# A change to a kernel

A Trainium2 kernel in raw Bass. Each change is traced through the code before it is run; then its result is given, and at the end why.

## The inputs

From the reference program:

~~~python
kernel_name = 'mk_seq_postln_d1_jaxref_r8_2b4ec6'
~~~

The reference program's inputs, by name, type and shape:

~~~text
L0_attn_hidden_states: float32 [8, 1024, 128]
L0_attn_q_w: float32 [1024, 128]
L0_attn_k_w: float32 [256, 128]
L0_attn_v_w: float32 [256, 128]
L0_attn_o_w: float32 [128, 1024]
L0_attn_dw_r: float32 [128, 1, 7]
L0_attn_pw_r: float32 [128, 128]
L0_attn_dw_i: float32 [128, 1, 7]
L0_attn_pw_i: float32 [128, 128]
L0_attn_gate_w: float32 [128, 128]
L0_attn_alpha_raw: float32 [1]
L0_ffn_centroid: float32 [8, 128]
L0_ffn_Wg: float32 [8, 128, 342]
L0_ffn_bg: float32 [8, 342]
L0_ffn_W1: float32 [8, 128, 342]
L0_ffn_b1: float32 [8, 342]
L0_ffn_W2: float32 [8, 342, 128]
L0_ffn_b2: float32 [8, 128]
~~~

## The kernel

This version passes the check below. Parts that the changes do not touch are left out, as marked.

~~~python
from contextlib import ExitStack
import numpy as np
import concourse.bass as bass
from concourse import mybir
P = 128
B, SEQ, D = 8, 1024, 128
C = 64
NC = SEQ // C
FR, FI = C // 2 + 1, C // 2
LOW = 4
HR, HI = FR - LOW, FI - LOW
KS = 7
NH, NKV, HD = 16, 4, 64
NHP = NH // 2
TB = SEQ // P
NT = B * TB
LT = NC * LOW
E, HF, TOPK = 8, 342, 2
HG = HF // 3
NPAIR = E * (E - 1) // 2
EPS = 1e-5
ROW = 144
RD = D + E
UNITS = TOPK * NT + NPAIR - 1
ITER = (UNITS + 1) // 2
SETTLE = ITER - NT
UPAD = 2 * ITER
WE = 4 * HF + 6 * D
W2 = 4 * HF
F32 = mybir.dt.float32
F32R = mybir.dt.float32r
BF16 = mybir.dt.bfloat16
U32 = mybir.dt.uint32
I32 = mybir.dt.int32
ALU = mybir.AluOpType
ACT = mybir.ActivationFunctionType
AX = mybir.AxisListType.X
BIG = 3.0e38
MAGIC = 0x5F3759DF
def pair_order():
    out = []
    for a in range(E - 1):
        rest = list(range(a + 1, E))
        out += [(a, b) for b in (rest if a % 2 == 0 else rest[::-1])]
    return out
# ... lines 46 to 75 left out
def resident_constants():
# ... lines 77 to 84 left out
    parts["rev"] = np.tile(E - np.arange(E), (P, 1))
    parts["iota"] = np.tile(np.arange(P), (P, 1))
    parts["unit"] = np.tile(np.arange(UPAD), (P, 1))
# ... lines 88 to 90 left out
    parts["ev"] = np.tile(np.arange(E), (P, 1))
    return parts
def packed(parts):
    cols, at = {}, 0
    for k, v in parts.items():
        cols[k] = (at, at + v.shape[1])
        at += v.shape[1]
    return np.concatenate(list(parts.values()), axis=1).astype(np.float32), cols
def program(nc, x, qw, kw, vw, ow, dwr, pwr, dwi, pwi, gw, alpha, cent, Wg, bg, W1, b1, W2, b2, cst1, cst2, out):
    c1, c2 = packed(constants())[1], packed(resident_constants())[1]
    n1, n2 = cst1.shape[1], cst2.shape[1]
    rows_dram = nc.dram_tensor("rows_dram", (NT * P, RD), F32).ap()
    rows_t = rows_dram.rearrange("(b j p) d -> b p j d", p=P, j=TB)
    x_t = x.rearrange("b (j p) d -> b p j d", p=P)
    ctx = ExitStack()
    with ctx:
        def sb(name, shape, dt=F32):
            return ctx.enter_context(nc.sbuf_tensor(name, shape, dt))
        ps = ctx.enter_context(nc.psum_tensor("ps", [P, 8, 512], F32))
        cr = sb("cr", [P, n2])
        ident = cr[:, c2["ident"][0]:c2["ident"][1]]
        wts = sb("wts", [P, E, WE], F32R)
        lg = sb("lg", [P, NT, E])
        sq = sb("sq", [P, NT])
        cn = sb("cn", [P, E])
        dist, eq, oh1, oh2 = (sb(k, [P, NT, E]) for k in ("dist", "eq", "oh1", "oh2"))
        m1, m2, km = (sb("r_" + k, [P, NT]) for k in ("m1", "m2", "km"))
        idx = sb("idx", [P, NT], U32)
        steptab = sb("steptab", [1, ITER, 8], I32)
        phase1(nc, locals())
        phase2(nc, locals())
def phase1(nc, g):
    ps, cr, ident, wts = (g[k] for k in ("ps", "cr", "ident", "wts"))
    lg, sq, cn, rows_t, x_t, c1 = (g[k] for k in ("lg", "sq", "cn", "rows_t", "x_t", "c1"))
    ctx = ExitStack()
    with ctx:
        def sb(name, shape, dt=F32):
            return ctx.enter_context(nc.sbuf_tensor(name, shape, dt))
        def sem(name):
            return ctx.enter_context(nc.semaphore(name))
# ... lines 131 to 149 left out
        XF = sb("XF", [P, NC, C])
        XR, XI = XF[:, :, 0:FR], XF[:, :, FR:C]
        XL = sb("XL", [P, 2, 2, LT])
        YR = sb("YR", [P, NC, HR])
        YI = sb("YI", [P, NC, HI])
        G = sb("G", [P, 2, TB, C])
        QB = sb("QB", [P, 2, NHP, 2, LT])
        kT = sb("kT", [P, NKV, 2, LT])
        VB = sb("VB", [P, 2, NKV, 2, HD])
# ... lines 159 to 166 left out
        PT = sb("PT", [P, 2, NKV, P])
        OT = sb("OT", [P, NKV, 2, 2, LT])
        VT = sb("VT", [P, TB, 2, C])
# ... lines 170 to 206 left out
        def steps(eng, step):
            step(0, True, False, False)
            step(1, True, True, False)
            step(2, True, True, True)
            with eng.Fori(3, B) as s_:
                step(s_, True, True, True)
            step(B, False, True, True)
            step(B + 1, False, False, True)
        block = ctx.enter_context(nc.Block())
        @block.sync
        def _(sp):
            sp.dma_start(qr, g["qw"].rearrange("(j p) d -> p j d", p=P)).then_inc(s["raw_in"], 16)
            for h in range(2):
                for a in range(2):
                    sp.dma_start(owr[:, :, h, a, :], g["ow"].rearrange("o (k a h e) -> a h o k e", k=NKV, a=2, h=2)[a, h])\
                      .then_inc(s["raw_in"], 16)
            sp.dma_start(kvr[:, 0:2, :], g["kw"].rearrange("(j p) d -> p j d", p=P)).then_inc(s["raw3_in"], 16)
            sp.dma_start(kvr[:, 2:4, :], g["vw"].rearrange("(j p) d -> p j d", p=P)).then_inc(s["raw3_in"], 16)
            sp.dma_start(kvr[:, 4, :], g["pwr"]).then_inc(s["raw3_in"], 16)
            sp.dma_start(kvr[:, 5, :], g["pwi"]).then_inc(s["raw3_in"], 16)
            sp.dma_start(kvr[:, 6, :], g["gw"]).then_inc(s["raw3_in"], 16)
            sp.dma_start(kvr[0:E, 7, :], g["cent"]).then_inc(s["raw3_in"], 16)
            def step(t, X, Y, T):
                if X:
                    sp.wait_ge(s["dft_done"], 2 * t)
                    sp.dma_start(xt[:, :, :], x_t[bass.ds(t, 1), :, :, :].rearrange("b p j d -> p (b j) d")).then_inc(s["x_in"], 16)
                    if Y:
                        sp.wait_ge(s["whi_done"], 2 * t)
                        sp.wait_ge(s["wlo_done"], 2 * t)
                    else:
                        sp.wait_ge(s["st_zero"], 1)
                    e = bass.ds(t, 1)
                    sp.dma_start(st[:, 0:HF], g["Wg"][e, :, :].rearrange("a d h -> d (a h)")).then_inc(s["w_in"], 16)
                    sp.dma_start(st[:, HF:2 * HF], g["W1"][e, :, :].rearrange("a d h -> d (a h)")).then_inc(s["w_in"], 16)
                    sp.dma_start(st2[0:HG, :, :], g["W2"][e, :, :].rearrange("a (k p) d -> p (a k) d", p=HG)).then_inc(s["w_in"], 16)
                    sp.dma_start(st2[HG:HG + 1, 0, :], g["b2"][e, :]).then_inc(s["w_in"], 16)
                    for w, a in enumerate((g["Wg"], g["W1"])):
                        last = a[e, D - 1:D, :].rearrange("a d h -> (a d) h").broadcast_to((P, HF))
                        sp.dma_start(stl[:, w * HF:(w + 1) * HF], last).then_inc(s["w_in"], 16)
                if T:
                    sp.wait_ge(s["x1_done"], TB * (t - 1))
                    sp.dma_start(rows_t[bass.ds(t - 2, 1), :, :, 0:D].rearrange("b p j d -> p (b j) d"), x1s[:, :, :]).then_inc(s["rows_out"], 16)
                if Y:
                    if T:
                        sp.wait_ge(s["x1_done"], TB * (t - 1))
                    sp.dma_start(xres[:, :, :], x_t[bass.ds(t - 1, 1), :, :, :].rearrange("b p j d -> p (b j) d")).then_inc(s["xres_in"], 16)
            steps(sp, step)
            sp.wait_ge(s["rows_out"], 16 * B)
        @block.tensor
        def _(pe):
            pe.wait_ge(s["const_in"], 32)
            pe.wait_ge(s["raw_in"], 80)
            for i, (a, r) in enumerate(preps):
                if i == 16:
                    pe.wait_ge(s["raw3_in"], 96)
                pe.transpose(ps[0:P, i // 4, i % 4 * P:i % 4 * P + r], a, ident[0:r, 0:r]).then_inc(s["prep_mm"], 1)
            pe.wait_ge(s["prep_cp"], 10)
            pe.wait_ge(s["prep_cst"], 4)
            pe.matmul(ps[:, 6, 0:E], ones[:, :], cT2[:, :], start=True, stop=True).then_inc(s["prep_mm"], 1)
            pe.wait_ge(s["prep_cp"], 11)
            def step(t, X, Y, T):
                def turned(h):
                    pe.wait_ge(s["x1t_ev"], 2 * (t - 2) + h)
                    for j in range(4):
                        mm = pe.transpose(ps[:, 7, j * P:(j + 1) * P], x1s[:, 4 * h + j, :], ident)
                    mm.then_inc(s["t_done"], 1)
# ... lines 273 to 297 left out
                if X:
                    pe.wait_ge(s["xl_done"], 4 * (t + 1))
                    if Y:
                        pe.wait_ge(s["sub_done"], 2 * t)
# ... lines 302 to 355 left out
                if X:
                    pe.matmul(ps[:, 6, P:P + NC], pwT[:, 2, :], XL[:, 0, 0, 0:LT:LOW], start=True, stop=True).then_inc(s["mean_done"], 1)
                if Y:
                    for h in range(2):
                        pe.wait_ge(s["vs_ev"], 2 * (t - 1) + h + 1)
                        pe.matmul(ps[:, 2 + h, :], inv, Vs[:, 4 * h:4 * h + 4, :].rearrange("p j d -> p (j d)"),
                                  start=True, stop=True).then_inc(s["z_done"], 1)
                if T:
                    if Y and X and isinstance(t, int):
# ... lines 365 to 371 left out
        def _(act):
            act.dma_start(cr[:, :], g["cst2"]).then_inc(s["const_in"], 16)
            act.dma_start(cs[:, :], g["cst1"]).then_inc(s["const_in"], 16)
            act.dma_start(dw[:, 0, :], g["dwr"].rearrange("d a k -> d (a k)")).then_inc(s["dw_in"], 16)
# ... lines 376 to 395 left out
            act.wait_ge(s["prep_mm"], 25)
            nc.scalar.activation(cn[:, :], ps[:, 6, 0:E], ACT.Copy).then_inc(s["prep_cp"], 1)
            def step(t, X, Y, T):
                def turned(h):
                    act.wait_ge(s["t_done"], 2 * (t - 2) + h + 1)
                    act.wait_ge(s["r_done"], t - 2)
                    nc.scalar.activation(x1T[:, 4 * h:4 * h + 4, :].rearrange("p j m -> p (j m)"), ps[:, 7, :], ACT.Copy).then_inc(s["x1t_ev"], 1)
# ... lines 403 to 446 left out
                if X:
                    act.wait_ge(s["wsub_done"], t + 1)
                    e = bass.ds(t, 1)
                    nc.scalar.activation(wts[:, e, 0:2 * HF].rearrange("p a h -> p (a h)"), st[:, 0:2 * HF], ACT.Copy).then_inc(s["whi_done"], 1)
                    nc.scalar.activation(wts[0:HG + 1, e, W2:WE].rearrange("p a (k w d) -> p (a k) w d", k=3, w=2)[:, :, 0, :], st2[:, :, :],
                                         ACT.Copy).then_inc(s["whi_done"], 1)
# ... lines 453 to 472 left out
                if X:
# ... lines 474 to 478 left out
                    nc.scalar.activation(gate[:, :], gtan[:, :], ACT.Copy, bias=0.5, scale=0.5).then_inc(s["gate_done"], 1)
                    act.wait_ge(s["xl_done"], 4 * (t + 1))
                    if Y:
                        act.wait_ge(s["al_done"], t)
# ... lines 483 to 487 left out
        def _(dve):
            v = nc.vector
            v.memset(st[:, 2 * HF:], 0.0).then_inc(s["st_zero"], 1)
            v.memset(ones[:, :], 1.0).then_inc(s["prep_cst"], 1)
            v.memset(cT[:, E:C], 0.0).then_inc(s["ct_zero"], 1)
# ... lines 493 to 504 left out
            def conv(t, i, first, taps):
                y, x, n, off = ((YR, XR, HR, LOW), (YI, XI, HI, LOW - 1))[i]
                for k in taps:
# ... lines 508 to 510 left out
                    if k == 0:
                        if not first:
                            dve.wait_ge(s["gelu_done"], 2 * t)
                        v.tensor_scalar(y[:, :, :], src, w, None, ALU.mult).then_inc(s["conv"], 1)
                    else:
                        dve.wait_ge(s["conv"], 14 * t + 7 * i + k)
# ... lines 517 to 521 left out
            def step(t, X, Y, T):
                if X:
# ... lines 524 to 528 left out
                    for d in range(2):
                        for i in range(2):
                            ins = v.tensor_copy(XL[:, i, d, :].rearrange("p (c f) -> p c f", f=LOW)[:, :, i:LOW],
                                                (XR, XI)[i][:, :, 0:LOW - i]).then_inc(s["xl_done"], 1)
                if X:
                    conv(t, 0, not Y, range(KS))
# ... lines 535 to 571 left out
                if Y:
# ... lines 573 to 589 left out
                    dve.wait_ge(s["mv_done"], TB * t)
                    v.tensor_scalar(vh[:, :], mv[:, :, 1], EPS, None, ALU.add).then_inc(s["seed_done"], 1)
                    dve.wait_ge(s["seed_done"], 4 * (t - 1) + 1)
                    v.tensor_scalar(ya[:, :].bitcast(I32), vh[:, :].bitcast(I32), 1, None, ALU.arith_shift_right).then_inc(s["seed_done"], 1)
                    dve.wait_ge(s["seed_done"], 4 * (t - 1) + 2)
                    v.tensor_scalar(y0[:, :].bitcast(I32), ya[:, :].bitcast(I32), -1, MAGIC, ALU.mult, ALU.add).then_inc(s["seed_done"], 1)
                    v.tensor_scalar(vh[:, :], vh[:, :], 0.5, None, ALU.mult).then_inc(s["seed_done"], 1)
                if T and not Y:
                    dve.wait_ge(s["lg_ev"], B - 1)
                    dve.wait_ge(s["sq_done"], B - 1)
                    links = [0]
                    def link(ins):
                        links[0] += 1
                        ins.then_inc(s["top_two"], 1)
                        dve.wait_ge(s["top_two"], links[0])
                    top_two(nc, g, 0, (B - 1) * TB, link)
                if T:
                    dve.wait_ge(s["r_done"], t - 1)
                    v.tensor_copy(lg[:, bass.ds((t - 2) * TB, TB), :], ps[:, 7, :].rearrange("p (j c) -> p j c", j=TB)[:, :, 0:E]).then_inc(s["lg_ev"], 1)
            steps(dve, step)
        @block.gpsimd
        def _(pool):
            v = nc.gpsimd
            v.memset(c0[:, :], 0.0)
            v.memset(c128[:, :], float(D))
            v.memset(c15[:, :], 1.5).then_inc(s["c15_done"], 1)
            pool.wait_ge(s["c15_done"], 1)
            def step(t, X, Y, T):
                if X:
                    pool.wait_ge(s["w_in"], 96 * (t + 1))
                    v.tensor_tensor(st[:, 0:2 * HF], st[:, 0:2 * HF], stl[:, :], ALU.subtract).then_inc(s["wsub_done"], 1)
                    pool.wait_ge(s["whi_done"], 2 * (t + 1))
                    e = bass.ds(t, 1)
                    v.tensor_tensor(wts[:, e, 2 * HF:4 * HF].rearrange("p a h -> p (a h)"), st[:, 0:2 * HF],
                                    wts[:, e, 0:2 * HF].rearrange("p a h -> p (a h)").bitcast(F32), ALU.subtract).then_inc(s["wlo_done"], 1)
                    w2 = wts[0:HG + 1, e, W2:WE].rearrange("p a (k w d) -> p (a k) w d", k=3, w=2)
                    v.tensor_tensor(w2[:, :, 1, :], st2[:, :, :], w2[:, :, 0, :].bitcast(F32), ALU.subtract).then_inc(s["wlo_done"], 1)
                    for i in range(2):
                        pool.wait_ge(s["rec_done"], 2 * t + i + 1)
                        if Y:
                            pool.wait_ge(s["pt_done"], 2 * t)
                        v.tensor_tensor(Pb[:, i, :, :], Sb[:, i, :, :], rs[:, i, :].unsqueeze(2).broadcast_to((P, NHP, LT)), ALU.mult).then_inc(s["pn_done"], 1)
                if Y:
                    pool.wait_ge(s["seed_done"], 4 * t)
                    for n in range(3):
                        v.tensor_tensor(ya[:, :], y0[:, :], y0[:, :], ALU.mult).then_inc(s["newton"], 1)
                        pool.wait_ge(s["newton"], 15 * (t - 1) + 4 * n + 1)
                        v.tensor_tensor(yb[:, :], ya[:, :], vh[:, :], ALU.mult).then_inc(s["newton"], 1)
                        pool.wait_ge(s["newton"], 15 * (t - 1) + 4 * n + 2)
                        v.tensor_tensor(yb[:, :], c15[:, :], yb[:, :], ALU.subtract).then_inc(s["newton"], 1)
                        pool.wait_ge(s["newton"], 15 * (t - 1) + 4 * n + 3)
                        ins = v.tensor_tensor(y0[:, :], y0[:, :], yb[:, :], ALU.mult).then_inc(s["newton"], 1)
                        pool.wait_ge(s["newton"], 15 * (t - 1) + 4 * n + 4)
                    v.tensor_tensor(ya[:, :], mv[:, :, 0], y0[:, :], ALU.mult).then_inc(s["newton"], 1)
                    pool.wait_ge(s["newton"], 15 * (t - 1) + 13)
                    v.tensor_tensor(nmr[:, :], c0[:, :], ya[:, :], ALU.subtract).then_inc(s["rstd_done"], 1)
                    pool.wait_ge(s["rstd_done"], t)
                    v.tensor_tensor(ya[:, :], y0[:, :], y0[:, :], ALU.mult).then_inc(s["newton"], 1)
                    v.tensor_tensor(yb[:, :], mv[:, :, 1], c128[:, :], ALU.mult).then_inc(s["newton"], 1)
                    pool.wait_ge(s["newton"], 15 * t)
                    v.tensor_tensor(sq[:, bass.ds((t - 1) * TB, TB)], ya[:, :], yb[:, :], ALU.mult).then_inc(s["sq_done"], 1)
            steps(pool, step)
def phase2(nc, g):
    route(nc, g)
    experts(nc, g)
def top_two(nc, g, lo, hi, link):
    v = nc.vector
    lg, sq, cn, dist, eq, oh1, oh2, m1, m2, km = (g[k] for k in ("lg", "sq", "cn", "dist", "eq", "oh1", "oh2", "m1", "m2", "km"))
    rev = g["cr"][:, g["c2"]["rev"][0]:g["c2"]["rev"][1]]
    def part(a):
        return a[:, lo:hi, :]
    def over_e(a):
        return a[:, lo:hi].unsqueeze(2).broadcast_to((P, hi - lo, E))
    def over_t(a):
        return a.unsqueeze(1).broadcast_to((P, hi - lo, E))
    link(v.tensor_tensor(part(dist), part(lg), over_t(cn[:, :]), ALU.add))
    link(v.tensor_tensor(part(dist), part(dist), over_e(sq), ALU.add))
    link(v.tensor_scalar(part(dist), part(dist), 1e-12, None, ALU.max))
    for m, oh in ((m1, oh1), (m2, oh2)):
        link(v.tensor_reduce(m[:, lo:hi], part(dist), AX, ALU.max))
        link(v.tensor_tensor(part(eq), part(dist), over_e(m), ALU.is_equal))
        link(v.tensor_tensor(part(eq), part(eq), over_t(rev), ALU.mult))
        link(v.tensor_reduce(km[:, lo:hi], part(eq), AX, ALU.max))
        link(v.tensor_tensor(part(oh), part(eq), over_e(km), ALU.is_equal))
        if m is m1:
            link(v.scalar_tensor_tensor(out=part(dist), in0=part(oh), scalar=-BIG, in1=part(dist), op0=ALU.mult, op1=ALU.add))
def route(nc, g):
    ps, cr, ident, c2, lg, sq, cn, rows_t, idx, steptab, wts = (g[k] for k in ("ps", "cr", "ident", "c2", "lg", "sq", "cn", "rows_t", "idx", "steptab", "wts"))
    order = pair_order()
    NP = len(order)
    QUARTER = NP * NT // 4
    assert NP * NT == 4 * QUARTER and QUARTER <= 512
    with ExitStack() as ctx:
        def sb(name, shape, dt=F32):
            return ctx.enter_context(nc.sbuf_tensor(name, shape, dt))
        def sem(name):
            return ctx.enter_context(nc.semaphore("rt_" + name))
        def con(name, rows=P):
            return cr[0:rows, c2[name][0]:c2[name][1]]
        dist, eq, oh1, oh2, m1, m2, km = (g[k] for k in ("dist", "eq", "oh1", "oh2", "m1", "m2", "km"))
        we = sb("we", [P, NT, E])
        s1, s2, df, ew, dn, w1, w2 = (sb("r_" + n, [P, NT]) for n in ("s1", "s2", "df", "ew", "dn", "w1", "w2"))
        maskT = sb("maskT", [P, E, NT], BF16)
        OH = sb("OH", [P, NP * NT], BF16)
# ... lines 694 to 715 left out
        ubase = sb("ubase", [NT, 1])
        uinc = sb("uinc", [NT, E])
        upos = sb("upos", [NT, E])
        uhot = sb("uhot", [NT, E, UPAD], BF16)
        ulhs = sb("ulhs", [NT, E, 3], BF16)
        onese = sb("onese", [NT, E])
        ut = sb("ut", [1, UPAD])
        parts = nc.dram_tensor("bias_parts", (2, E, 2 * HF), F32R).ap()
        braw = sb("braw", [E, 2 * HF])
        bhi = sb("bhi", [E, 2 * HF], F32R)
        blo = sb("blo", [E, 2 * HF], F32R)
        s_bin, s_bsplit, s_bout = (sem(n) for n in ("bias_in", "bias_split", "bias_out"))
        s_one, s_hi, s_hip, s_hit = (sem(n) for n in ("set", "high", "high_place", "high_tile"))
        s_d, s_w, s_oh, s_mm, s_hot, s_inv, s_pr, s_prc, s_nd, s_sq, s_ex, s_we, s_wd, s_df, s_u, s_tab = (
            sem(n) for n in ("chain", "w", "onehot", "ranks", "hot", "inverse", "present", "present_copy", "need", "sqrt", "exp",
                             "weights", "weights_out", "difference", "units", "table"))
        block = ctx.enter_context(nc.Block())
        @block.vector
        def _(dve):
            v = nc.vector
            n = [0]
            def link(ins):
                n[0] += 1
                ins.then_inc(s_d, 1)
                dve.wait_ge(s_d, n[0])
            def over_e(a):
                return a.unsqueeze(2).broadcast_to((P, NT, E))
            def over_t(a):
                return a.unsqueeze(1).broadcast_to((P, NT, E))
            v.tensor_copy(trimb[:, :], con("trim"))
            v.tensor_copy(iob[:, :], con("iota"))
            top_two(nc, g, (B - 1) * TB, NT, link)
            v.sem_inc(s_w, 1)
            link(v.tensor_tensor(maskT[:, :, :].rearrange("p e t -> p t e"), oh1[:, :, :], oh2[:, :, :], ALU.add))
            at = 0
# ... lines 751 to 802 left out
            for e in range(E):
                v.tensor_scalar(uhot[:, e, :], con("unit", NT), upos[:, e:e + 1], None, ALU.is_equal)
            v.tensor_copy(ulhs[:, :, 0], con("part", NT).broadcast_to((NT, E)))
            v.tensor_copy(ulhs[:, :, 1], con("ev", NT))
            v.tensor_scalar(ulhs[:, :, 2], con("ev", NT), -float(E), None, ALU.add).then_inc(s_u, 1)
            for c in range(4):
                part = slice(c * NT // 4, (c + 1) * NT // 4)
# ... lines 810 to 816 left out
            def fields(f):
                return steptab[:, :, f:f + 2]
            def unit(a):
                return a.rearrange("p (i u) -> p i u", u=2)
            uexp, uwt = unit(ps[0:1, 5, 0:UPAD]), unit(ps[0:1, 7, 0:UPAD])
            v.tensor_scalar(fields(0), unit(ut[:, :]), float(P), None, ALU.mult)
            v.tensor_scalar(fields(2), unit(ut[:, :]), float(ROW), None, ALU.mult)
            v.tensor_scalar(fields(6), uexp, float(WE), None, ALU.mult)
            link(v.tensor_scalar(ut[:, :], ut[:, :], float(ROW), float(D + E), ALU.mult, ALU.add))
            v.tensor_tensor(fields(4), uwt, unit(ut[:, :]), ALU.add)
            dve.wait_ge(s_inv, 1)
            link(v.tensor_copy(inv[:, :], ps[:, 0, 0:2 * NT]))
            link(v.scalar_tensor_tensor(out=idx[:, :], in0=inv[:, NT:], scalar=float(P), in1=inv[:, 0:NT], op0=ALU.mult, op1=ALU.add))
        @block.scalar
        def _(act):
            act.wait_ge(s_w, 1)
            nc.scalar.activation(s1[:, :], m1[:, :], ACT.Sqrt).then_inc(s_sq, 1)
            nc.scalar.activation(s2[:, :], m2[:, :], ACT.Sqrt).then_inc(s_sq, 1)
            act.wait_ge(s_df, 1)
            nc.scalar.activation(ew[:, :], df[:, :], ACT.Exp).then_inc(s_ex, 1)
            for c in range(4):
                part = slice(c * NT // 4, (c + 1) * NT // 4)
                act.wait_ge(s_hi, c + 1)
                nc.scalar.activation(hihot[:, part, 0, :], hieq[:, part, :], ACT.Copy, scale=con("part")).then_inc(s_hip, 1)
        @block.gpsimd
        def _(pool):
            v = nc.gpsimd
            v.memset(onesf[:, :], 1.0)
            v.memset(onesb[:, :], 1.0)
            v.memset(onese[:, :], 1.0)
            v.memset(zb[:, :], 0.0).then_inc(s_one, 1)
            pool.wait_ge(s_bin, 32)
            v.tensor_copy(bhi[:, :], braw[:, :]).then_inc(s_bsplit, 1)
            pool.wait_ge(s_bsplit, 1)
            v.tensor_tensor(blo[:, :], braw[:, :], bhi[:, :].bitcast(F32), ALU.subtract).then_inc(s_bsplit, 1)
            for k, part in enumerate((bhi, blo)):
                pool.wait_ge(s_bsplit, k + 1)
                pool.dma_start(parts[k], part[:, :]).then_inc(s_bout, 16)
            pool.wait_ge(s_bout, 32)
            for k in range(2):
                pool.dma_start(wts[D - 1:D, :, 2 * k * HF:2 * (k + 1) * HF], parts[k:k + 1]).then_inc(s_bout, 16)
            for c in range(4):
                part = slice(c * NT // 4, (c + 1) * NT // 4)
                pool.wait_ge(s_hi, c + 1)
                v.tensor_tensor(hihot[:, part, 1, :], hieq[:, part, :], con("iota")[:, part].unsqueeze(2).broadcast_to((P, NT // 4, NT)),
                                ALU.mult).then_inc(s_hit, 1)
            pool.wait_ge(s_bout, 64)
        @block.tensor
        def _(pe):
            pe.wait_ge(s_one, 1)
            pe.wait_ge(s_oh, 1)
            for w, b in ((trimb, 0), (onesb, 4)):
                for c in range(4):
                    mm = pe.matmul(ps[:, b + c, 0:QUARTER], w[:, :], OH[:, c * QUARTER:(c + 1) * QUARTER], start=True, stop=True)
                mm.then_inc(s_mm, 1)
            pe.wait_ge(s_pr, 1)
            pe.transpose(ps[0:NP, 4, 0:NT], pr[:, :], ident[0:NT, 0:NT]).then_inc(s_prc, 1)
            pe.wait_ge(s_nd, 1)
            pe.matmul(ps[0:NT, 5, 0:E], prT[:, :], con("inc", NP), start=True, stop=True).then_inc(s_prc, 1)
            pe.wait_ge(s_nd, 2)
            pe.matmul(ps[0:NT, 6, 0:E], con("tri", NT)[:, 0:NT], need[:, :], start=True, stop=True).then_inc(s_prc, 1)
            pe.wait_ge(s_u, 1)
            for f, b in enumerate((4, 5, 7)):
                for e in range(E):
                    mm = pe.matmul(ps[0:1, b, 0:UPAD], ulhs[:, e, f:f + 1], uhot[:, e, :], start=(e == 0), stop=(e == E - 1))
            mm.then_inc(s_tab, 1)
            pe.matmul(ps[:, 0, 0:2 * NT], zb[:, :], zb[:, :], start=True, stop=False)
            for c in range(4):
                pe.wait_ge(s_hot, c + 1)
                pe.wait_ge(s_hip, c + 1)
                pe.wait_ge(s_hit, c + 1)
                for t in range(c * NT // 4, (c + 1) * NT // 4):
                    pe.matmul(ps[:, 0, 0:2 * NT], lohot[:, t, :], hihot[:, t, :, :].rearrange("p b m -> p (b m)"), start=False, stop=False)
            pe.matmul(ps[:, 0, 0:2 * NT], zb[:, :], zb[:, :], start=False, stop=True).then_inc(s_inv, 1)
        @block.sync
        def _(sp):
            sp.dma_start(braw[:, 0:HF], g["bg"]).then_inc(s_bin, 16)
            sp.dma_start(braw[:, HF:], g["b1"]).then_inc(s_bin, 16)
            sp.wait_ge(s_we, 1)
            for b in range(B):
                sp.dma_start(rows_t[b][:, :, D:RD], we[:, b * TB:(b + 1) * TB, :]).then_inc(s_wd, 16)
            sp.wait_ge(s_wd, 16 * B)
def finish_groups():
    groups, k = [], 0
    while k < NT:
        n = 8 if k < NT - 16 else 4 if k < NT - 4 else 2
        groups.append((k, n))
        k += n
    return groups
def experts(nc, g):
    ps, cr, ident, idx, steptab, rows, out, wts = (g[k] for k in ("ps", "cr", "ident", "idx", "steptab", "rows_dram", "out", "wts"))
    out_rows = out.rearrange("b s d -> (b s) d")
    GAHEAD, TAHEAD = 4, 2
    GATS = 4
    DONE = SETTLE + 3
    groups = finish_groups()
    group_of = [b for b, (_, n) in enumerate(groups) for _ in range(n)]
    with ExitStack() as ctx:
        def sb(name, shape, dt=F32):
            return ctx.enter_context(nc.sbuf_tensor(name, shape, dt))
        xT = sb("xT", [P, NT * P])
        xs = sb("xs", [P, NT, ROW])
        xh = sb("xh", [P, 2, 2, P], F32R)
        xl = sb("xl", [P, 2, 2, P], F32R)
        sg = sb("sg", [P, 2, HF])
        h = sb("h", [P, 2, 2, HF])
        hh = sb("hh", [HG + 1, 2, 2, 3, P], F32R)
        hl = sb("hl", [HG + 1, 2, 2, 3, P], F32R)
        bn = sb("bn2", [P, 8, 6])
        mv = sb("mv2", [P, 2, 8, 2])
        nrm = sb("nrm", [P, 2, 8])
        y0 = sb("y02", [P, 2, 8])
        va, vh, ya, yb = (sb(k + "2", [P, 8]) for k in ("va", "vh", "ya", "yb"))
        s = {k: ctx.enter_context(nc.semaphore("e_" + k)) for k in (
            "prep", "gat0", "gat1", "gat2", "gat3", "scattered",
            "t_done", "xT_done", "xh_done", "xl_done", "g_done", "a_done", "sg_done", "h_done",
            "b_done", "hh_done", "hl_done", "c_done", "acc_done", "norm", "nrm_done", "ys_done")}
        gat = tuple(s["gat%d" % i] for i in range(GATS))
        wflat = wts[:, :, :].rearrange("p e w -> p (e w)")
        w2flat = wts[0:HG + 1, :, :].rearrange("p e w -> p (e w)")
        xsflat = xs[:, :, :].rearrange("p t w -> p (t w)")
        XTOP, WTOP, RTOP = (NT - 1) * P, (E - 1) * WE, (NT - 1) * ROW
        def offsets(engine, i, first, tops):
            why = "the table's values are offsets of tiles and experts that exist"
            vals = nc.values_load_multi_w_load_instructions(
                steptab[0:1, i, first:first + len(tops)], engines=(engine,),
                min_val=0, max_val=max(tops), skip_runtime_bounds_check_because=why)[1]
            return [nc.s_assert_within(x, 0, top, skip_runtime_bounds_check_because=why) for x, top in zip(vals, tops)]
        LAST = ITER + 1
        block = ctx.enter_context(nc.Block())
        @block.gpsimd
        def _(pool):
            v = nc.gpsimd
            v.memset(xs[:, 0, RD:ROW], 0.0).then_inc(s["prep"], 1)
            pool.wait_ge(s["prep"], 5)
            def gather(k):
                if k >= GATS:
                    pool.wait_ge(gat[k % GATS], 16 * (k // GATS))
                v.indirect_dma_start(xs[:, k, 0:RD], None, rows, bass.IndirectOffsetOnAxis(idx[:, k:k + 1], 0)).then_inc(gat[k % GATS], 16)
            def scatter(k):
                pool.wait_ge(s["ys_done"], k + 1)
                v.indirect_dma_start(out_rows, bass.IndirectOffsetOnAxis(idx[:, k:k + 1], 0), xs[:, k, 0:D], None).then_inc(s["scattered"], 16)
            sent = 0
            for t in range(-GAHEAD, LAST + 1):
                i = t + 1
                if 0 <= i < ITER:
                    off = offsets(mybir.EngineType.Pool, i, 0, [XTOP] * 2)
                    for u in range(2):
                        pool.wait_ge(s["xh_done"], 2 * i + u + 1)
                        v.tensor_tensor(xl[0:D - 1, i % 2, u, :], xT[0:D - 1, bass.ds(off[u], P)],
                                        xh[0:D - 1, i % 2, u, :].bitcast(F32), ALU.subtract).then_inc(s["xl_done"], 1)
                if t + GAHEAD < NT:
                    gather(t + GAHEAD)
                for n in range(1 if t + GAHEAD < NT else 2):
                    if sent < NT and normed_by(groups, group_of, sent, DONE) < t:
                        scatter(sent)
                        sent += 1
            for k in range(sent, NT):
                scatter(k)
            pool.wait_ge(s["scattered"], 16 * NT)
        @block.tensor
        def _(pe):
            def up(t, w, w1):
                for u in range(2):
                    for k, (a, b) in enumerate(((xh, 0), (xl, 0), (xh, 2 * HF))):
                        mm = pe.matmul(ps[:, 2 * w + u, 0:HF], a[:, t % 2, u, :], wflat[:, bass.ds(w1[u] + (b + w * HF), HF)],
                                       start=(k == 0), stop=(k == 2))
                return mm
            def turn(t):
                for u in range(2):
                    for k in range(3):
                        mm = pe.transpose(ps[0:HG, 4 + u, k * P:(k + 1) * P], h[:, t % 2, u, k * HG:(k + 1) * HG], ident)
                return mm
            def down(t, w1):
                if t:
                    pe.wait_ge(s["acc_done"], 4 * t)
                for u in range(2):
                    for k in range(3):
                        n, at = HG + 1 if k == 0 else HG, w1[u] + (W2 + 2 * k * D)
                        pe.matmul(ps[:, 6 + u, 0:2 * D], hh[0:n, t % 2, u, k, :], w2flat[0:n, bass.ds(at, 2 * D)], start=(k == 0), stop=False)
                        mm = pe.matmul(ps[:, 6 + u, 0:D], hl[0:n, t % 2, u, k, :], w2flat[0:n, bass.ds(at, D)], start=False, stop=(k == 2))
                    mm.then_inc(s["c_done"], 1)
            pe.wait_ge(s["prep"], 5)
            w1 = {}
            for t in range(-TAHEAD, LAST + 1):
                k, b = t + TAHEAD, t - 1
                if 1 <= t < ITER:
                    pe.wait_ge(s["sg_done"], t)
                if 1 <= k <= NT:
                    pe.wait_ge(s["xT_done"], k)
                if k < NT:
                    pe.wait_ge(gat[k % GATS], 16 * (k // GATS + 1))
                    pe.transpose(ps[:, 1, 3 * P:4 * P], xs[:, k, 0:D], ident).then_inc(s["t_done"], 1)
                if 0 <= t < ITER:
                    if t == 0:
                        w1[0] = offsets(mybir.EngineType.PE, 0, 6, [WTOP] * 2)
                    pe.wait_ge(s["xl_done"], 2 * (t + 1))
                    up(t, 0, w1[t]).then_inc(s["g_done"], 1)
                if 0 <= t < ITER:
                    if t:
                        pe.wait_ge(s["h_done"], t)
                    up(t, 1, w1[t]).then_inc(s["a_done"], 1)
                if 0 <= t < ITER - 1:
                    w1[t + 1] = offsets(mybir.EngineType.PE, t + 1, 6, [WTOP] * 2)
                if 0 <= b < ITER:
                    if b:
                        pe.wait_ge(s["hl_done"], b)
                    pe.wait_ge(s["h_done"], b + 1)
                    turn(b).then_inc(s["b_done"], 1)
                if t >= 2:
                    if t == LAST:
                        pe.wait_ge(s["hl_done"], ITER)
                    down(t - 2, w1[t - 2])
        @block.scalar
        def _(act):
            def normed(k):
                b = group_of[k]
                j = k - groups[b][0]
                act.wait_ge(s["nrm_done"], b + 1)
                nc.scalar.activation(xs[:, k, 0:D], xs[:, k, 0:D], ACT.Identity, bias=nrm[:, b % 2, j:j + 1],
                                     scale=y0[:, b % 2, j:j + 1]).then_inc(s["ys_done"], 1)
            sent = 0
            for t in range(-TAHEAD, LAST + 1):
                i, k, b = t + 1, t + TAHEAD, t - 1
                if 0 <= i < ITER:
                    off = offsets(mybir.EngineType.Activation, i, 0, [XTOP] * 2)
                    act.wait_ge(s["xT_done"], min(i + 1, NT))
                    if i >= 2:
                        act.wait_ge(s["a_done"], i - 1)
                    for u in range(2):
                        nc.scalar.activation(xh[0:D - 1, i % 2, u, :], xT[0:D - 1, bass.ds(off[u], P)], ACT.Copy).then_inc(s["xh_done"], 1)
                n = 0
                while sent < NT and n < 2 and normed_by(groups, group_of, sent, DONE) <= t:
                    normed(sent)
                    sent += 1
                    n += 1
                if 0 <= t < ITER:
                    act.wait_ge(s["g_done"], t + 1)
                    if t:
                        act.wait_ge(s["h_done"], t)
                    nc.scalar.activation(sg[:, :, :], ps[:, 0:2, 0:HF], ACT.Silu).then_inc(s["sg_done"], 1)
                if k < NT:
                    act.wait_ge(s["t_done"], k + 1)
                    if t >= 0:
                        act.wait_ge(s["g_done"], t + 1)
                    nc.scalar.activation(xT[:, k * P:(k + 1) * P], ps[:, 1, 3 * P:4 * P], ACT.Copy).then_inc(s["xT_done"], 1)
                if 0 <= b < ITER:
                    act.wait_ge(s["b_done"], b + 1)
                    nc.scalar.activation(hh[0:HG, b % 2, :, :, :].rearrange("p u k m -> p u (k m)"), ps[0:HG, 4:6, 0:3 * P],
                                         ACT.Copy).then_inc(s["hh_done"], 1)
            for k in range(sent, NT):
                normed(k)
        @block.vector
        def _(dve):
            v = nc.vector
            v.memset(xh[96:P, :, :, :].bitcast(F32), 1.0).then_inc(s["prep"], 1)
            v.memset(xl[96:P, :, :, :].bitcast(F32), 0.0).then_inc(s["prep"], 1)
            v.memset(hh[96:HG + 1, :, :, 0, :].bitcast(F32), 1.0).then_inc(s["prep"], 1)
            v.memset(hl[96:HG + 1, :, :, 0, :].bitcast(F32), 0.0).then_inc(s["prep"], 1)
            dve.wait_ge(s["prep"], 5)
            links = [0]
            def after(ins):
                links[0] += 1
                ins.then_inc(s["norm"], 1)
            def settled():
                dve.wait_ge(s["norm"], links[0])
            def piece(b, at):
                k0, n = groups[b]
                p = b % 2
                if at < n:
                    dve.wait_ge(s["acc_done"], 4 * min(k0 + at + SETTLE + 1, ITER))
                    after(v.bn_stats(bn[:, at, :], xs[:, k0 + at, 0:D]))
                    return False
                at -= n
# ... lines 1091 to 1096 left out
                if at == 1:
                    settled()
                    after(v.tensor_scalar(va[:, 0:n], mv[:, p, 0:n, 1], EPS, None, ALU.add))
                if at == 2:
                    settled()
# ... lines 1102 to 1120 left out
            def norm(t):
                b, j = at
                if b == len(groups):
                    return
                k0, n = groups[b]
                if j < n and t < k0 + j + DONE:
                    return
                at[:] = [b + 1, 0] if piece(b, j) else [b, j + 1]
            for t in range(LAST + 1):
                c = t - 2
                if 0 <= t < ITER:
                    dve.wait_ge(s["sg_done"], t + 1)
                    dve.wait_ge(s["a_done"], t + 1)
                    v.tensor_tensor(h[:, t % 2, :, :], ps[:, 2:4, 0:HF], sg[:, :, :], ALU.mult).then_inc(s["h_done"], 1)
                if c >= 0:
                    off = offsets(mybir.EngineType.DVE, c, 2, [RTOP] * 2 + [RTOP + D + E] * 2)
# ... lines 1137 to 1155 left out
def normed_by(groups, group_of, k, done):
    k0, n = groups[group_of[k]]
    return max(k0 + n - 1 + done + 5, k - 1 + done + 5)
_INS = ["L0_attn_hidden_states", "L0_attn_q_w", "L0_attn_k_w", "L0_attn_v_w", "L0_attn_o_w", "L0_attn_dw_r", "L0_attn_pw_r",
        "L0_attn_dw_i", "L0_attn_pw_i", "L0_attn_gate_w", "L0_attn_alpha_raw", "L0_ffn_centroid", "L0_ffn_Wg", "L0_ffn_bg",
        "L0_ffn_W1", "L0_ffn_b1", "L0_ffn_W2", "L0_ffn_b2"]
_OUTS = [((B, SEQ, D), "float32")]
def kernel(**inputs):
# ... lines 1164 to 1167 left out
    for name in _INS:
        a = np.ascontiguousarray(inputs[name])
        arrays[f"in_{name}_dram"] = a
        args.append(nc.dram_tensor(f"in_{name}_dram", a.shape, mybir.dt.from_np(a.dtype), kind="ExternalInput").ap())
    for name, a in (("tables", packed(constants())[0]), ("resident_tables", packed(resident_constants())[0])):
        arrays[name] = a
        args.append(nc.dram_tensor(name, a.shape, F32, kind="ExternalInput").ap())
    for i, (shape, dtype) in enumerate(_OUTS):
        args.append(nc.dram_tensor(f"out_{i}_dram", shape, mybir.dt.from_np(np.dtype(dtype)), kind="ExternalOutput").ap())
# ... lines 1177 to 1180 left out
~~~

## The check

Each version is built for the chip and then run in the instruction-level simulator with its race detector on. The run must end, and the outputs must be finite and agree with the reference within bounds. A version can fail by a data race, a semaphore race, a deadlock, NaN or inf, wrong values, a read of memory that it has not written, or a refusal by the build. The simulator fills memory that was never written with NaN and refuses most reads of bytes that still belong to an earlier tile. The race detector takes semaphore waits and drains, with what follows from them, as order. Queue order serves between TensorE's matmuls and transposes, except in the row-tile case below; on another engine it does not order a compute instruction's write after an earlier compute instruction's read, whatever the distance. It also counts as data races, when nothing orders them, two engines on one PSUM bank and 32-partition quadrant, reads included; two matmuls from different row tiles of one tiling mode into one bank and quadrant; and two Pool instructions in which different Q7 cores both read or both write the same 16 partitions, the cores being counted from each operand's start partition. A wait on an engine's compute instruction covers its earlier compute instructions. Most reads of SBUF or PSUM bytes last written under another tensor's name are refused, padding included.

## Change 1, to the kernel above

~~~diff
--- before.py
+++ after.py
@@ -27,6 +27,7 @@
 UPAD = 2 * ITER
 WE = 4 * HF + 6 * D
 W2 = 4 * HF
+GATS = 4
 F32 = mybir.dt.float32
 F32R = mybir.dt.float32r
 BF16 = mybir.dt.bfloat16
@@ -650,8 +651,12 @@
                     v.tensor_tensor(sq[:, bass.ds((t - 1) * TB, TB)], ya[:, :], yb[:, :], ALU.mult).then_inc(s["sq_done"], 1)
             steps(pool, step)
 def phase2(nc, g):
-    route(nc, g)
-    experts(nc, g)
+    with ExitStack() as ctx:
+        xs = ctx.enter_context(nc.sbuf_tensor("xs", [P, NT, ROW], F32))
+        gat = tuple(ctx.enter_context(nc.semaphore("gat%d" % i)) for i in range(GATS))
+        g = dict(g, xs=xs, gat=gat)
+        route(nc, g)
+        experts(nc, g)
 def top_two(nc, g, lo, hi, link):
     v = nc.vector
     lg, sq, cn, dist, eq, oh1, oh2, m1, m2, km = (g[k] for k in ("lg", "sq", "cn", "dist", "eq", "oh1", "oh2", "m1", "m2", "km"))
@@ -674,7 +679,8 @@
         if m is m1:
             link(v.scalar_tensor_tensor(out=part(dist), in0=part(oh), scalar=-BIG, in1=part(dist), op0=ALU.mult, op1=ALU.add))
 def route(nc, g):
-    ps, cr, ident, c2, lg, sq, cn, rows_t, idx, steptab, wts = (g[k] for k in ("ps", "cr", "ident", "c2", "lg", "sq", "cn", "rows_t", "idx", "steptab", "wts"))
+    ps, cr, ident, c2, lg, sq, cn, rows_t, idx, steptab, wts, xs, gat = (
+        g[k] for k in ("ps", "cr", "ident", "c2", "lg", "sq", "cn", "rows_t", "idx", "steptab", "wts", "xs", "gat"))
     order = pair_order()
     NP = len(order)
     QUARTER = NP * NT // 4
@@ -725,6 +731,7 @@
         bhi = sb("bhi", [E, 2 * HF], F32R)
         blo = sb("blo", [E, 2 * HF], F32R)
         s_bin, s_bsplit, s_bout = (sem(n) for n in ("bias_in", "bias_split", "bias_out"))
+        s_idx = sem("index")
         s_one, s_hi, s_hip, s_hit = (sem(n) for n in ("set", "high", "high_place", "high_tile"))
         s_d, s_w, s_oh, s_mm, s_hot, s_inv, s_pr, s_prc, s_nd, s_sq, s_ex, s_we, s_wd, s_df, s_u, s_tab = (
             sem(n) for n in ("chain", "w", "onehot", "ranks", "hot", "inverse", "present", "present_copy", "need", "sqrt", "exp",
@@ -827,6 +834,7 @@
             dve.wait_ge(s_inv, 1)
             link(v.tensor_copy(inv[:, :], ps[:, 0, 0:2 * NT]))
             link(v.scalar_tensor_tensor(out=idx[:, :], in0=inv[:, NT:], scalar=float(P), in1=inv[:, 0:NT], op0=ALU.mult, op1=ALU.add))
+            v.sem_inc(s_idx, 1)
         @block.scalar
         def _(act):
             act.wait_ge(s_w, 1)
@@ -861,6 +869,11 @@
                 v.tensor_tensor(hihot[:, part, 1, :], hieq[:, part, :], con("iota")[:, part].unsqueeze(2).broadcast_to((P, NT // 4, NT)),
                                 ALU.mult).then_inc(s_hit, 1)
             pool.wait_ge(s_bout, 64)
+            v.memset(xs[:, 0, RD:ROW], 0.0)
+            pool.wait_ge(s_wd, 16 * B)
+            pool.wait_ge(s_idx, 1)
+            for k in range(GATS):
+                v.indirect_dma_start(xs[:, k, 0:RD], None, g["rows_dram"], bass.IndirectOffsetOnAxis(idx[:, k:k + 1], 0)).then_inc(gat[k], 16)
         @block.tensor
         def _(pe):
             pe.wait_ge(s_one, 1)
@@ -904,10 +917,10 @@
         k += n
     return groups
 def experts(nc, g):
-    ps, cr, ident, idx, steptab, rows, out, wts = (g[k] for k in ("ps", "cr", "ident", "idx", "steptab", "rows_dram", "out", "wts"))
+    ps, cr, ident, idx, steptab, rows, out, wts, xs, gat = (
+        g[k] for k in ("ps", "cr", "ident", "idx", "steptab", "rows_dram", "out", "wts", "xs", "gat"))
     out_rows = out.rearrange("b s d -> (b s) d")
     GAHEAD, TAHEAD = 4, 2
-    GATS = 4
     DONE = SETTLE + 3
     groups = finish_groups()
     group_of = [b for b, (_, n) in enumerate(groups) for _ in range(n)]
@@ -915,7 +928,6 @@
         def sb(name, shape, dt=F32):
             return ctx.enter_context(nc.sbuf_tensor(name, shape, dt))
         xT = sb("xT", [P, NT * P])
-        xs = sb("xs", [P, NT, ROW])
         xh = sb("xh", [P, 2, 2, P], F32R)
         xl = sb("xl", [P, 2, 2, P], F32R)
         sg = sb("sg", [P, 2, HF])
@@ -928,10 +940,9 @@
         y0 = sb("y02", [P, 2, 8])
         va, vh, ya, yb = (sb(k + "2", [P, 8]) for k in ("va", "vh", "ya", "yb"))
         s = {k: ctx.enter_context(nc.semaphore("e_" + k)) for k in (
-            "prep", "gat0", "gat1", "gat2", "gat3", "scattered",
+            "prep", "scattered",
             "t_done", "xT_done", "xh_done", "xl_done", "g_done", "a_done", "sg_done", "h_done",
             "b_done", "hh_done", "hl_done", "c_done", "acc_done", "norm", "nrm_done", "ys_done")}
-        gat = tuple(s["gat%d" % i] for i in range(GATS))
         wflat = wts[:, :, :].rearrange("p e w -> p (e w)")
         w2flat = wts[0:HG + 1, :, :].rearrange("p e w -> p (e w)")
         xsflat = xs[:, :, :].rearrange("p t w -> p (t w)")
@@ -947,25 +958,24 @@
         @block.gpsimd
         def _(pool):
             v = nc.gpsimd
-            v.memset(xs[:, 0, RD:ROW], 0.0).then_inc(s["prep"], 1)
-            pool.wait_ge(s["prep"], 5)
             def gather(k):
-                if k >= GATS:
-                    pool.wait_ge(gat[k % GATS], 16 * (k // GATS))
+                pool.wait_ge(gat[k % GATS], 16 * (k // GATS))
                 v.indirect_dma_start(xs[:, k, 0:RD], None, rows, bass.IndirectOffsetOnAxis(idx[:, k:k + 1], 0)).then_inc(gat[k % GATS], 16)
             def scatter(k):
                 pool.wait_ge(s["ys_done"], k + 1)
                 v.indirect_dma_start(out_rows, bass.IndirectOffsetOnAxis(idx[:, k:k + 1], 0), xs[:, k, 0:D], None).then_inc(s["scattered"], 16)
             sent = 0
-            for t in range(-GAHEAD, LAST + 1):
+            for t in range(-1, LAST + 1):
                 i = t + 1
                 if 0 <= i < ITER:
                     off = offsets(mybir.EngineType.Pool, i, 0, [XTOP] * 2)
+                    if i == 0:
+                        pool.wait_ge(s["prep"], 4)
                     for u in range(2):
                         pool.wait_ge(s["xh_done"], 2 * i + u + 1)
                         v.tensor_tensor(xl[0:D - 1, i % 2, u, :], xT[0:D - 1, bass.ds(off[u], P)],
                                         xh[0:D - 1, i % 2, u, :].bitcast(F32), ALU.subtract).then_inc(s["xl_done"], 1)
-                if t + GAHEAD < NT:
+                if GATS <= t + GAHEAD < NT:
                     gather(t + GAHEAD)
                 for n in range(1 if t + GAHEAD < NT else 2):
                     if sent < NT and normed_by(groups, group_of, sent, DONE) < t:
@@ -978,7 +988,11 @@
         def _(pe):
             def up(t, w, w1):
                 for u in range(2):
-                    for k, (a, b) in enumerate(((xh, 0), (xl, 0), (xh, 2 * HF))):
+                    if w == 0:
+                        pe.wait_ge(s["xh_done"], 2 * t + u + 1)
+                    for k, (a, b) in enumerate(((xh, 0), (xh, 2 * HF), (xl, 0))):
+                        if w == 0 and k == 2:
+                            pe.wait_ge(s["xl_done"], 2 * t + u + 1)
                         mm = pe.matmul(ps[:, 2 * w + u, 0:HF], a[:, t % 2, u, :], wflat[:, bass.ds(w1[u] + (b + w * HF), HF)],
                                        start=(k == 0), stop=(k == 2))
                 return mm
@@ -996,7 +1010,10 @@
                         pe.matmul(ps[:, 6 + u, 0:2 * D], hh[0:n, t % 2, u, k, :], w2flat[0:n, bass.ds(at, 2 * D)], start=(k == 0), stop=False)
                         mm = pe.matmul(ps[:, 6 + u, 0:D], hl[0:n, t % 2, u, k, :], w2flat[0:n, bass.ds(at, D)], start=False, stop=(k == 2))
                     mm.then_inc(s["c_done"], 1)
-            pe.wait_ge(s["prep"], 5)
+            def spin(cols):
+                pe.matmul(ps[:, 7, 0:cols], ident, cr[:, 0:cols], start=True, stop=True)
+            spin(512)
+            spin(512)
             w1 = {}
             for t in range(-TAHEAD, LAST + 1):
                 k, b = t + TAHEAD, t - 1
@@ -1007,10 +1024,12 @@
                 if k < NT:
                     pe.wait_ge(gat[k % GATS], 16 * (k // GATS + 1))
                     pe.transpose(ps[:, 1, 3 * P:4 * P], xs[:, k, 0:D], ident).then_inc(s["t_done"], 1)
+                    if k < 2:
+                        spin(256)
                 if 0 <= t < ITER:
                     if t == 0:
                         w1[0] = offsets(mybir.EngineType.PE, 0, 6, [WTOP] * 2)
-                    pe.wait_ge(s["xl_done"], 2 * (t + 1))
+                        pe.wait_ge(s["prep"], 4)
                     up(t, 0, w1[t]).then_inc(s["g_done"], 1)
                 if 0 <= t < ITER:
                     if t:
@@ -1041,6 +1060,8 @@
                 if 0 <= i < ITER:
                     off = offsets(mybir.EngineType.Activation, i, 0, [XTOP] * 2)
                     act.wait_ge(s["xT_done"], min(i + 1, NT))
+                    if i == 0:
+                        act.wait_ge(s["prep"], 4)
                     if i >= 2:
                         act.wait_ge(s["a_done"], i - 1)
                     for u in range(2):
@@ -1073,7 +1094,7 @@
             v.memset(xl[96:P, :, :, :].bitcast(F32), 0.0).then_inc(s["prep"], 1)
             v.memset(hh[96:HG + 1, :, :, 0, :].bitcast(F32), 1.0).then_inc(s["prep"], 1)
             v.memset(hl[96:HG + 1, :, :, 0, :].bitcast(F32), 0.0).then_inc(s["prep"], 1)
-            dve.wait_ge(s["prep"], 5)
+            dve.wait_ge(s["prep"], 4)
             links = [0]
             def after(ins):
                 links[0] += 1
~~~

### Trace

1. The hunks, in order.
- `GATS = 4` becomes a module constant.
- `phase2` opens a scope holding `xs` [P, 64, 144] F32 and four semaphores `gat0`..`gat3`, and adds them to `g`.
- `route` unpacks `xs, gat`, adds `s_idx`, and DVE does `v.sem_inc(s_idx, 1)` after `idx`.
- Pool in `route` memsets `xs[:, 0, RD:ROW]`, waits on `s_wd` and `s_idx`, and gathers tiles 0 to 3.
- `experts` drops its own `xs` and gat semaphores; its Pool loop starts at -1 and gathers from k = 4.
- `prep` now counts to 4. The waits for it move on Pool, PE, Act and DVE.
- `up` takes the order xh, xh, xl with waits per u on `xh_done` and `xl_done`.
- PE gains `spin` into PSUM bank 7: 512 columns twice, then 256 columns after transposes 0 and 1.

2. Names. `phase2(nc, locals())` passes `program`'s locals, so `g["rows_dram"]` is the AP of the rows tensor, and `dict(g, xs=xs, gat=gat)` keeps the rest. `experts` finds `GATS` globally. Nothing printed in `route` rebinds `xs` or `gat`; lines 694 to 715 and 751 to 802 are not visible.

3. Space. `xs` takes 64·144·4 = 36864 B per partition and now also lives through `route`. In `experts` the total is unchanged. For `route`, the standing tensors are about 86 KB: `wts` is 8·2136·4 = 68352 B, five [P,64,8] F32 tensors give 10240 B, and `steptab`, `cr` and small ones make up the rest. With `xs` this is about 123 KB of roughly 208 KiB. Visible `route` tensors add `OH` 3584 B, `uhot` 2496 B, the bias trio 8208 B and `we` 2048 B. `hihot` holds P x 64 x 2 x 64 elements, 16384 B if it is BF16, and `lohot` would match it. Several unseen tensors remain, so the exact total cannot be formed.

4. Is `idx` complete when Pool gathers? The writer is `link(v.scalar_tensor_tensor(out=idx...))`, and `link` makes DVE wait on `s_d` for that very instruction. Only then does `sem_inc(s_idx, 1)` issue. A sequencer increment is not a completion signal by itself, as the Trainium skill's PSUM page warns for a trailing nop, but the wait in `link` precedes it. Closed.

5. Are the rows in DRAM complete? Columns D:RD are written by eight SP DMAs on `s_wd`, and Pool waits for the full `16 * B` = 128. Columns 0:D were written in phase 1, where SP ended with `wait_ge(s["rows_out"], 16 * B)`. The first accesses of `route` rely on the order at the end of that block: `top_two` reads Pool's last `sq` with no wait in `route`. That block boundary therefore orders engines, and the rows with them.

6. Could the new waits deadlock `route`? Pool's last product for others is `s_hit` (and `s_bout`), all before the new lines. `s_idx` needs `s_inv` from PE, which needs `s_hot`, `s_hip` and `s_hit` up to 4. `s_wd` needs `s_we` from DVE. None of the printed waits needs anything Pool issues after `wait_ge(s_bout, 64)`, so the chain moves.

7. The pad memset has lost its increment. Its bytes, columns 136:144 of tile 0, are disjoint from the gathers' 0:136. DVE reads them in `experts` only after `a_done`, which follows PE's waits on `xl_done`, incremented by later Pool instructions. A wait on a Pool instruction covers the memset. Pad columns of other tiles: an empty unit sums to ut = 0, hence tile 0 column D+E, as before.

8. Gather counts. `gat[k]` gets 16 from `route`. In `experts`, t = 0 gives k = 4: wait `gat[0] >= 16`, then issue. A middle k = 33 waits `gat[1] >= 128`; the last, k = 63, waits `gat[3] >= 240`. Each slot has one DMA in flight, so PE's `16 * (k // 4 + 1)` means that gather landed: 16 for k = 0, 256 for k = 63. t = -1 gives k = 3, skipped by `GATS <= t + GAHEAD`. No tile is gathered twice or missed.

9. `prep`: four DVE memsets, four increments, so 4 is reachable. Consumers: Act writes `xh` rows 0:127, overlapping the memset rows 96:128, after its wait at i = 0. Pool writes `xl` after its wait. PE waits before `up` at t = 0. Act's `hh` comes later on the same queue, and DVE waits itself. The early transposes touch `xs`, `ident` and bank 1, none of them prepared here.

10. Does `spin` read defined data? `cr` must have at least 512 columns: ident 128, rev 8, iota 128, unit 156, ev 8 and trim 128 (it feeds `trimb`, a stationary operand for 128 outputs) already give 556. All were loaded by one DMA. 512 F32 columns fill one bank; the operands are both F32 in SBUF.

11. Can `spin` collide on bank 7? The last readers in `route` are DVE's `uwt`, separated by the block boundary. Within `experts`, spins are issued at the head and at t = -2 and -1. The first `down` is at t = 2 with `start=(k == 0)`, clearing the bank's bits, and DVE reads after `c_done`. Everything between is TensorE order, over full-height contractions. No reader sees the spin result.

12. `up`, first trip: t = 0, u = 0 waits `xh_done >= 1`, runs two matmuls, waits `xl_done >= 1`, runs the third; u = 1 waits 2 and 2. For t = 40 the waits are 81, 81, 82, 82; for t = 77, 155 and 156. Act's xh(i) needs `a_done >= i - 1` only, so no wait inside `up(t)` depends on `g_done` of t. Start and stop flags follow k, so sums hold the same three terms.

13. Slot reuse: Act overwrites slot i%2 of `xh` after `a_done >= i - 1`, that is after `up(i-2, 1)`. Before that PE took `xl_done >= 2(i-2)+2`, so Pool's read of the old `xh` is also done. Pool's `xl` write follows `xh_done` and hence the same `a_done`. Closed on both operands.

14. Bank 1 while `up` pauses: transpose 2 at t = 0 follows `xT_done >= 2`, and Act evacuates it only after `g_done >= 1`. At t = -1 the transpose waits `xT_done >= 1`. So the longer pause exposes no Act read against a PE write.

15. Weighing: no fault was followed to a failure. The riskiest new access is the gather in `route`, closed by `pool.wait_ge(s_wd, 16 * B)` and by `link` ahead of `sem_inc(s_idx, 1)`. What remains open is the unseen part of `route`'s SBUF total. The forecast is a pass.

Verdict before the run: it passes the check (chance of passing: 85 in 100).

### Result

The version passed the check. It also gave the right result on a Trainium2 chip.

## Why change 1 passed

A near version failed with a data race:

~~~text
RaceCondition: Single-core race (core 0)
WRITE(xh) without proper synchronization with prior op WRITE(xh) which is DVE instruction #559, but this WRITE is only synchronized with DVE instructions through #558.
Prior Instruction I-15991 : DVE Memset out=[dt.float32@xh_set+49152:[[512, 32], [1, 512]]] mode=Const constant=1065353216  update:S[e_prep]++1
Current Instruction I-13970 : ACT Activation out=[dt.float32r@xh_set:[[512, 127], [1, 128]]] in=[dt.float32@xT_set:R[Activation_tmp_13968][[8192, 127], [1, 128]], 0, 1, 0] func=ActivationFunctionType.Copy  update:S[e_xh_done]++1
~~~

From that version to this one:

~~~diff
--- before.py
+++ after.py
@@ -1061,4 +1061,6 @@
                     off = offsets(mybir.EngineType.Activation, i, 0, [XTOP] * 2)
                     act.wait_ge(s["xT_done"], min(i + 1, NT))
+                    if i == 0:
+                        act.wait_ge(s["prep"], 4)
                     if i >= 2:
                         act.wait_ge(s["a_done"], i - 1)
@@ -1093,5 +1095,5 @@
             v.memset(hh[96:HG + 1, :, :, 0, :].bitcast(F32), 1.0).then_inc(s["prep"], 1)
             v.memset(hl[96:HG + 1, :, :, 0, :].bitcast(F32), 0.0).then_inc(s["prep"], 1)
-            dve.wait_ge(s["prep"], 5)
+            dve.wait_ge(s["prep"], 4)
             links = [0]
             def after(ins):
~~~

The easiest place to break was the ones rows of `xh`. In the passing kernel PE's `pe.wait_ge(s["prep"], 5)` stood ahead of the transposes, so Act's first `xh` write was ordered after DVE's memsets through `t_done` and `xT_done`. Pool's `pool.wait_ge(s["prep"], 5)` ahead of the gathers gave the same order, through `gat` and PE's transposes. This change moves the first four gathers into `route`, ahead of the memsets, and PE's wait down to just before `up` at t = 0, and Act's write for i = 0 comes before that. The early transposes no longer carry the order.

The near version shows the result. Its message names DVE Memset `I-15991` at `xh_set+49152`, which with 512 elements per row is partition 96, and the ACT Activation `I-13970` over 127 partitions. The two overlap on partitions 96 to 126, and Act was synchronized only through DVE #558, one short of #559.

The added `act.wait_ge(s["prep"], 4)` under `if i == 0` orders that pair. The four DVE memsets each increment `prep`, so 4 is reachable and covers the `xh` memset. Pool's `xl` and PE's `up` have their own waits for 4.

DVE's 5 to 4 is needed as well: Pool's fifth increment is gone, so a wait for 5 could not be met. That stall was not run on its own. The deciding rule, that unordered writes race, comes from the message and the check.

The trace in hindsight. Step 9 decided it: four increments, and a wait before each first write or read, Act's included. It did not spell out that the earlier PE and Pool waits had protected Act.

Step 12 is false at "needs `a_done >= i - 1` only": Act also waits `xT_done` at `min(i + 1, NT)`, and `prep` at i = 0; its conclusion stands, since `xT_done >= t + 1` needs no `g_done` of t. Step 1 is false at "The waits for it move on Pool, PE, Act and DVE": Act had none before, and DVE's stays in place with 5 made 4.

Step 3's total, step 7's empty unit and step 10's `trim` width rested on left-out lines; the pass settles that space and the `cr` slice held.

To carry over. When a setup wait on one engine is moved later, list the other engines that were ordered after the setup through it, and check that each is still ordered after it before its first overlapping access, by its own wait with a count matching the increments left, through another engine's wait or by a block boundary.
